# A change to a kernel

A Trainium2 kernel in Tile for eight cores. Each change is traced through the code before it is run; then its result is given, and at the end why.

## The inputs

From the reference program:

~~~python
kernel_name = 'mk_flamingo_gated_d1_seqx_r8_808dc8'
~~~

The reference program's inputs, by name, type and shape, before any split over the cores:

~~~text
x: bfloat16 [2, 512, 128]
ctx_1024: bfloat16 [2, 32, 128]
g_xattn: bfloat16 [1]
g_ffn: bfloat16 [1]
L0_xattn_Wq: bfloat16 [128, 128]
L0_xattn_bq: bfloat16 [128]
L0_xattn_Wk: bfloat16 [128, 128]
L0_xattn_bk: bfloat16 [128]
L0_xattn_Wv: bfloat16 [128, 128]
L0_xattn_bv: bfloat16 [128]
L0_xattn_Wo: bfloat16 [128, 128]
L0_ffn_Wg: bfloat16 [8, 128]
L0_ffn_W1: bfloat16 [8, 128, 512]
L0_ffn_b1: bfloat16 [8, 512]
L0_ffn_W2: bfloat16 [8, 512, 128]
L0_ffn_b2: bfloat16 [8, 128]
~~~

## The kernel

This version passes the check below.

~~~python
import numpy as np
import ml_dtypes
from concourse import mybir
import concourse.bass as bass
BF = mybir.dt.bfloat16
F32 = mybir.dt.float32
U32 = mybir.dt.uint32
ACT = mybir.ActivationFunctionType
ALU = mybir.AluOpType
AX = mybir.AxisListType
ENG = mybir.EngineType
def input_shard_spec():
    return {
        "x": (("core_a",), ("core_b", "hbm"), None),
        "ctx_1024": (("core_a",), None, None),
    }
def kernel(tc, ins, outs):
    with tc.sbuf_pool(name="sb", bufs=1) as sb, tc.psum_pool(name="ps", bufs=1) as ps:
        body(tc, ins, outs, sb, ps)
def body(tc, ins, outs, sb, ps):
    nc = tc.nc
    out = outs[0]
    x, ctx = ins["x"], ins["ctx_1024"]
    Wq, Wk, Wv, Wo = (ins["L0_xattn_" + n] for n in ("Wq", "Wk", "Wv", "Wo"))
    bq, bk, bv = (ins["L0_xattn_" + n] for n in ("bq", "bk", "bv"))
    Wg, W1, b1, W2, b2 = (ins["L0_ffn_" + n] for n in ("Wg", "W1", "b1", "W2", "b2"))
    V, A, P, T, SY = nc.vector, nc.scalar, nc.gpsimd, nc.tensor, nc.sync
    every = [sb.tile([128, 512], BF, name="every%d" % h) for h in range(2)]
    with tc.manual_schedule(engines={ENG.PE, ENG.Activation, ENG.DVE, ENG.Pool, ENG.SP}):
        def S(shape, dt, name):
            return sb.tile(shape, dt, name=name)
        def bank(n, dt, name):
            return ps.tile([128, 512 if dt == F32 else 1024], dt, name=name, offset=2048 * n)
        def mm(o, l, r, start, stop):
            return T.matmul(o, l, r, start=start, stop=stop, skip_group_check=True)
        x_sb = S([128, 128], BF, "x_sb")
        ctx_sb = S([128, 128], BF, "ctx_sb")
        wk_sb, wq_sb, wv_sb, wo_sb = (S([128, 128], BF, n) for n in ("wk_sb", "wq_sb", "wv_sb", "wo_sb"))
        bkc, bqc, bvc = (S([128, 1], BF, n) for n in ("bkc", "bqc", "bvc"))
        gc = S([128, 2], BF, "gc")
        BR = S([128, 512], BF, "BR")
        wg_sb = S([128, 128], BF, "wg_sb")
        b2s = S([128, 128], BF, "b2s")
        w1_sb = S([128, 8, 512], BF, "w1_sb")
        w2_sb = S([128, 8, 4, 128], BF, "w2_sb")
        dummy = S([128, 512], BF, "dummy")
        ident = S([128, 128], BF, "ident")
        perm = S([128, 2, 16, 4], BF, "perm")
        mask16 = S([128, 16], BF, "mask16")
        em = S([128, 4, 16], BF, "em")
        Gx = S([128, 128], BF, "Gx")
        eps, one = S([128, 1], F32, "eps"), S([128, 1], F32, "one")
        A.preload_act_table_set("natural_log_exp_and_others")
        V.memset(dummy[:], 0.0)
        V.memset(ident[:], 0.0)
        V.memset(perm[:], 0.0)
        V.memset(mask16[:], 1.0)
        V.memset(em[:], 1.0)
        V.memset(eps[:], 1e-5)
        V.memset(one[:], 1.0)
        V.memset(ctx_sb[32:64, :], 0.0)
        V.memset(ctx_sb[64:128, :], 0.0)
        V.memset(BR[:], 0.0)
        V.memset(wg_sb[:], 0.0)
        V.memset(b2s[:], 0.0)
        V.memset(Gx[:], 0.0)
        SY.dma_start(out=x_sb[:], in_=x[0])
        SY.dma_start(out=wk_sb[:], in_=Wk[:, :])
        SY.dma_start(out=ctx_sb[0:32, :], in_=ctx[0])
        SY.dma_start(out=wq_sb[:], in_=Wq[:, :])
        SY.dma_start(out=bkc[:], in_=bk[:].unsqueeze(1))
        SY.dma_start(out=bqc[:], in_=bq[:].unsqueeze(1))
        SY.dma_start(out=wv_sb[:], in_=Wv[:, :])
        SY.dma_start(out=gc[:, 0:1], in_=ins["g_xattn"][:].unsqueeze(0).to_broadcast([128, 1]))
        SY.dma_start(out=gc[:, 1:2], in_=ins["g_ffn"][:].unsqueeze(0).to_broadcast([128, 1]))
        SY.dma_start(out=wo_sb[:], in_=Wo[:, :])
        SY.dma_start(out=wg_sb[0:8, :], in_=Wg[:, :])
        SY.dma_start(out=BR[0:8, :], in_=b1[:, :])
        SY.dma_start(out=bvc[:], in_=bv[:].unsqueeze(1))
        for e in range(0, 8, 2):
            SY.dma_start(out=w1_sb[:, e:e + 2, :], in_=W1[e:e + 2].rearrange("e h i -> h e i"))
        SY.dma_start(out=b2s[0:8, :], in_=b2[:, :])
        for e in range(0, 8, 2):
            SY.dma_start(out=w2_sb[:, e:e + 2], in_=W2[e:e + 2].rearrange("e (p c) h -> p e c h", c=4))
        P.affine_select(out=ident[:], in_=ident[:], compare_op=ALU.not_equal, fill=1.0, base=0,
                        pattern=[[-1, 128]], channel_multiplier=1)
        P.affine_select(out=perm[:], in_=perm[:], compare_op=ALU.not_equal, fill=1.0, base=0,
                        pattern=[[-4, 2], [-8, 16], [-1, 4]], channel_multiplier=1)
        permf = perm[:].rearrange("p h a b -> p (h a b)")
        P.affine_select(out=mask16[:], in_=mask16[:], compare_op=ALU.is_ge, fill=0.0, base=0,
                        pattern=[[-8, 16]], channel_multiplier=1)
        P.affine_select(out=mask16[:], in_=mask16[:], compare_op=ALU.is_ge, fill=0.0, base=7,
                        pattern=[[8, 16]], channel_multiplier=-1)
        kmask = S([128, 16, 32], BF, "kmask")
        P.tensor_copy(kmask[:], mask16[:].unsqueeze(2).to_broadcast([128, 16, 32]))
        P.affine_select(out=em[:], in_=em[:], compare_op=ALU.is_ge, fill=0.0, base=0,
                        pattern=[[128, 4], [-32, 16]], channel_multiplier=1)
        P.affine_select(out=em[:], in_=em[:], compare_op=ALU.is_ge, fill=0.0, base=31,
                        pattern=[[-128, 4], [32, 16]], channel_multiplier=-1)
        ef = S([128, 4, 16, 8], BF, "ef")
        for j in range(4):
            P.tensor_copy(ef[:, j], em[:, j].unsqueeze(2).to_broadcast([128, 16, 8]))
        tgx, tgf = S([128, 1], F32, "tgx"), S([128, 1], F32, "tgf")
        P.tensor_scalar(tgx[:], gc[:, 0:1], 30.0, None, op0=ALU.min)
        P.tensor_scalar(tgf[:], gc[:, 1:2], 30.0, None, op0=ALU.min)
        cent = S([128, 128], BF, "cent")
        V.tensor_scalar(cent[:], ident[:], -1.0 / 128, None, op0=ALU.add)
        iota = S([128, 8], F32, "iota")
        P.iota(iota[:], pattern=[[1, 8]], base=0, channel_multiplier=0, allow_small_or_imprecise_dtypes=True)
        wb = bank(7, F32, "wb")
        def warm(k, n=512):
            for _ in range(k):
                mm(wb[:, 0:n], dummy[:, 0:128], dummy[:, 0:n], True, True)
        def sel(r, n):
            return ident[:, r:r + 1].to_broadcast([128, n])
        b1v = BR[:].rearrange("e (p c) -> e p c", c=4)
        hp = {}
        hbank = (5, 6, 7, 2, 3, 0, 4, 1)
        def prefill(e, cs=(0, 1, 2, 3)):
            first = e not in hp
            if first:
                hp[e] = bank(hbank[e], F32, "hp%d" % e)
            for c in cs:
                mm(hp[e][:, 128 * c:128 * c + 128], b1v[:, :, c], sel(e, 128), first and c == cs[0], False)
        warm(4)
        warm(2, 128)
        st1 = S([128, 6], F32, "st1")
        V.bn_stats(st1[:], x_sb[:])
        mv1 = S([128, 2], F32, "mv1")
        V.bn_aggr(mv1[:], st1[:])
        ln1 = S([128, 1], F32, "ln1")
        r1 = S([128, 1], BF, "r1")
        xc = S([128, 128], BF, "xc")
        V.tensor_scalar(xc[:], x_sb[:], mv1[:, 0:1], None, op0=ALU.subtract)
        t0 = bank(0, BF, "t0")
        T.transpose(t0[:, 0:128], wk_sb[:], ident[:])
        warm(1, 128)
        t1 = bank(3, BF, "t1")
        T.transpose(t1[:, 0:128], ctx_sb[:], ident[:])
        wkT = S([128, 128], BF, "wkT")
        A.activation(ln1[:], mv1[:, 1:2], ACT.Ln, bias=eps[:])
        A.copy(wkT[:], t0[:, 0:128])
        A.activation(r1[:], ln1[:], ACT.Exp, scale=-0.5)
        t3 = bank(1, F32, "t3")
        mm(t3[:, 0:128], xc[:], permf, True, True)
        warm(2, 128)
        t2 = bank(2, BF, "t2")
        T.transpose(t2[:, 0:128], wq_sb[:], ident[:])
        ctxT = S([128, 4, 32], BF, "ctxT")
        V.tensor_copy(ctxT[:], t1[:, 0:32].unsqueeze(1).to_broadcast([128, 4, 32]))
        wqT = S([128, 128], BF, "wqT")
        V.tensor_copy(wqT[:], t2[:, 0:128])
        xcT = S([128, 128], BF, "xcT")
        A.copy(xcT[:], t3[:, 0:128])
        kt = bank(0, F32, "kt")
        mm(kt[:, 0:32], wkT[:], ctxT[:, 0], True, True)
        rb = bank(4, F32, "rb")
        mm(rb[:, 0:128], r1[:].to_broadcast([128, 128]), permf, True, True)
        warm(3, 128)
        ktb = S([128, 32], BF, "ktb")
        A.activation(ktb[:], kt[:, 0:32], ACT.Identity, bias=bkc[:])
        rbs = S([128, 128], F32, "rbs")
        A.copy(rbs[:], rb[:, 0:128])
        q0 = bank(1, F32, "q0")
        mm(q0[:, 0:128], wqT[:], xcT[:], True, True)
        warm(3, 128)
        KB = S([128, 16, 32], BF, "KB")
        KBf = KB[:].rearrange("p h m -> p (h m)")
        def mask_k(i):
            V.tensor_tensor(KB[:, 8 * i:8 * i + 8], ktb[:].unsqueeze(1).to_broadcast([128, 8, 32]),
                            kmask[:, 8 * i:8 * i + 8], op=ALU.mult)
        mask_k(0)
        qT = S([128, 128], BF, "qT")
        V.tensor_tensor(qT[:], q0[:, 0:128], rbs[:], op=ALU.mult)
        mask_k(1)
        sA, sB = bank(2, F32, "sA"), bank(3, F32, "sB")
        sTA, sTB = bank(0, F32, "sTA"), bank(4, F32, "sTB")
        bqb = bqc[:].to_broadcast([128, 128])
        nm = S([128, 16], BF, "nm")
        pT = S([128, 512], BF, "pT")
        v4 = bank(6, F32, "v4")
        v4b = S([128, 128], BF, "v4b")
        A.activation(tgx[:], tgx[:], ACT.Exp, scale=2.0)
        for i, s in enumerate((sA, sB)):
            mm(s[:, 0:256], bqb, KBf[:, 256 * i:256 * i + 256], True, False)
            mm(s[:, 0:256], qT[:], KBf[:, 256 * i:256 * i + 256], False, True)
            if i == 0:
                t5 = bank(5, BF, "t5")
                T.transpose(t5[:, 0:128], wv_sb[:], ident[:])
                wvT = S([128, 128], BF, "wvT")
                A.copy(wvT[:], t5[:, 0:128])
            V.tensor_reduce(nm[:, 8 * i:8 * i + 8], s[:, 0:256].rearrange("p (h m) -> p h m", h=8), AX.X, ALU.max,
                            negate=True)
        for i, s in enumerate((sTA, sTB)):
            for j in range(2):
                k = 256 * i + 128 * j
                mm(s[:, 128 * j:128 * j + 128], KBf[:, k:k + 128], bqb, j == 0, False)
                mm(s[:, 128 * j:128 * j + 128], KBf[:, k:k + 128], qT[:], False, False)
                if i == 1 and j == 0:
                    mm(v4[:, 0:128], ctxT[:].rearrange("p j m -> p (j m)"), wvT[:], True, True)
        A.activation(tgx[:], tgx[:], ACT.Ln, bias=one[:])
        A.activation(tgx[:], tgx[:], ACT.Exp, scale=-1.0)
        A.copy(v4b[:], v4[:, 0:128])
        VB = S([128, 4, 128], BF, "VB")
        V.tensor_tensor(VB[:], v4b[:].unsqueeze(1).to_broadcast([128, 4, 128]),
                        ef[:].rearrange("p j h d -> p j (h d)"), op=ALU.mult)
        P.tensor_scalar(tgx[:], tgx[:], -2.0, 1.0, op0=ALU.mult, op1=ALU.add)
        for i, s in enumerate((sTA, sTB)):
            for h in range(8):
                p = 32 * (h % 4)
                T.matmul(s[p:p + 32, 128 * (h // 4):128 * (h // 4) + 128],
                         nm[:, 8 * i + h:8 * i + h + 1].to_broadcast([128, 32]), ident[:], start=False, stop=True,
                         tile_position=(0, p), skip_group_check=True)
            A.activation(pT[:, 256 * i:256 * i + 256], s[:, 0:256], ACT.Exp, scale=8 ** -0.5)
        xw = bank(5, F32, "xw")
        xtp, wgp, wop = xw[:, 384:512], xw[:, 0:64].bitcast(BF), xw[:, 128:384]
        T.transpose(wgp, wg_sb[:], ident[:])
        mm(xtp, x_sb[:], permf, True, False)
        mm(wop[:, 0:128], wo_sb[:], cent[:], False, False)
        mm(wop[:, 128:256], wo_sb[:], ident[:], False, False)
        wgT = S([128, 8], BF, "wgT")
        V.tensor_copy(wgT[:], wgp[:, 0:8])
        xT = S([128, 128], BF, "xT")
        prefill(2)
        x2c, x2r = bank(0, F32, "x2c"), bank(1, F32, "x2r")
        V.memset(x2c[:, 128:129], (128 * 1e-5) ** 0.5)
        A.activation(tgf[:], tgf[:], ACT.Exp, scale=2.0)
        smp, otp = bank(2, F32, "smp"), bank(3, F32, "otp")
        cw, b1c = S([128, 8], BF, "cw"), S([128, 8], F32, "b1c")
        for j in range(4):
            mm(smp[:, 0:128], ef[:, j].rearrange("p h d -> p (h d)"), pT[:, 128 * j:128 * j + 128], j == 0, j == 3)
        mm(v4[:, 256:264], cent[:], wgT[:], False, True)
        mm(v4[:, 272:280], b1v[:, :, 0], ident[:, 0:8], False, True)
        for j in range(4):
            mm(otp[:, 0:128], VB[:, j], pT[:, 128 * j:128 * j + 128], j == 0, j == 3)
        woT = S([128, 264], BF, "woT")
        V.tensor_scalar(woT[:, 0:256], wop[:, 0:256], tgx[:], None, op0=ALU.mult)
        V.tensor_copy(xT[:], xtp)
        V.tensor_copy(cw[:], v4[:, 256:264])
        lsm = S([128, 128], F32, "lsm")
        A.activation(lsm[:], smp[:, 0:128], ACT.Ln)
        rsm = S([128, 128], F32, "rsm")
        A.activation(rsm[:], lsm[:], ACT.Exp, scale=-1.0)
        A.activation(tgf[:], tgf[:], ACT.Ln, bias=one[:])
        A.activation(tgf[:], tgf[:], ACT.Exp, scale=-1.0)
        P.tensor_scalar(tgf[:], tgf[:], -2.0, 1.0, op0=ALU.mult, op1=ALU.add)
        hg = S([128, 1], F32, "hg")
        P.tensor_scalar(hg[:], tgf[:], 0.5, None, op0=ALU.mult)
        prefill(6)
        mm(v4[:, 264:272], wo_sb[:], cw[:], False, True)
        V.tensor_scalar(woT[:, 256:264], v4[:, 264:272], tgx[:], None, op0=ALU.mult)
        bvb = bvc[:].to_broadcast([128, 128])
        x2t = x2r[:, 256:384]
        mm(x2c[:, 0:128], xT[:], cent[:], True, False)
        mm(x2r[:, 0:128], xT[:], ident[:], True, False)
        mm(x2r[:, 128:136], xT[:], cw[:], False, False)
        mm(x2t, cent[:], xT[:], False, False)
        mm(x2c[:, 0:128], bvb, woT[:, 0:128], False, False)
        mm(x2t, woT[:, 0:128], bvb, False, False)
        prefill(3, (0, 1))
        mm(x2r[:, 0:136], bvb, woT[:, 128:264], False, False)
        oT = S([128, 128], BF, "oT")
        V.tensor_tensor(oT[:], otp[:, 0:128], rsm[:], op=ALU.mult)
        V.tensor_copy(b1c[:], v4[:, 272:280])
        mm(x2c[:, 0:128], oT[:], woT[:, 0:128], False, True)
        mm(x2r[:, 0:136], oT[:], woT[:, 128:264], False, False)
        mm(x2t, woT[:, 0:128], oT[:], False, True)
        prefill(3, (2, 3))
        sq = S([128, 129], F32, "sq")
        ss = S([128, 1], F32, "ss")
        A.activation(sq[:], x2c[:, 0:129], ACT.Square, accum_out=ss[:])
        lg = S([128, 8], F32, "lg")
        V.tensor_copy(lg[:], x2r[:, 128:136])
        x2ts = S([128, 128], F32, "x2ts")
        V.tensor_copy(x2ts[:], x2t)
        top = S([128, 8], F32, "top")
        V.max(top[:], lg[:])
        x2s = S([128, 128], F32, "x2s")
        V.tensor_copy(x2s[:], x2r[:, 0:128])
        ln2 = S([128, 1], F32, "ln2")
        r2 = S([128, 1], BF, "r2")
        A.activation(ln2[:], ss[:], ACT.Ln, scale=1.0 / 128)
        A.activation(r2[:], ln2[:], ACT.Exp, scale=-0.5)
        A.preload_act_table_set("gelu_and_others")
        prefill(0)
        prefill(5, (1, 2, 3))
        rb2 = hp[5][:, 0:128]
        mm(rb2, r2[:].to_broadcast([128, 128]), ident[:], False, True)
        prefill(1)
        prefill(4)
        idx = S([128, 8], U32, "idx")
        V.max_index(idx[:], top[:], lg[:])
        dl, dr = S([128, 1], F32, "dl"), S([128, 1], F32, "dr")
        V.tensor_scalar(dl[:], top[:, 0:1], top[:, 1:2], -0.5, op0=ALU.subtract, op1=ALU.mult)
        idf = S([128, 2], F32, "idf")
        V.tensor_copy(idf[:], idx[:, 0:2])
        xmT = S([128, 128], BF, "xmT")
        V.tensor_tensor(xmT[:], rb2, x2ts[:], op=ALU.mult)
        V.tensor_tensor(dr[:], dl[:], r2[:], op=ALU.mult)
        m1, md, ms, G0, G = (S([128, 8], F32, n) for n in ("m1", "md", "ms", "G0", "G"))
        V.tensor_scalar(m1[:], iota[:], idf[:, 0:1], None, op0=ALU.is_equal)
        V.scalar_tensor_tensor(md[:], iota[:], idf[:, 1:2], m1[:], op0=ALU.is_equal, op1=ALU.subtract)
        V.scalar_tensor_tensor(ms[:], iota[:], idf[:, 1:2], m1[:], op0=ALU.is_equal, op1=ALU.add)
        th = S([128, 1], F32, "th")
        A.activation(th[:], dr[:], ACT.Tanh)
        V.scalar_tensor_tensor(G0[:], md[:], th[:], ms[:], op0=ALU.mult, op1=ALU.add)
        V.tensor_scalar(G[:], G0[:], hg[:], None, op0=ALU.mult)
        V.tensor_scalar(Gx[:, 0:8], G0[:], hg[:], None, op0=ALU.mult)
        hT = {}
        def up(e):
            w1v = w1_sb[:, e, :].rearrange("k (p c) -> k p c", c=4)
            for c in range(4):
                mm(hp[e][:, 128 * c:128 * c + 128], w1v[:, :, c], xmT[:], False, c == 3)
            hT[e] = S([128, 512], BF, "hT%d" % e)
            A.activation(hT[e][:], hp[e][:], ACT.Gelu)
        acc = {}
        mine = S([128, 128], BF, "mine")
        ob = {}
        def exp(e):
            ob[e] = bank(hbank[e if e < 7 else 0], F32, "o%d" % e)
            for c in range(4):
                mm(ob[e][:, 0:128], hT[e][:, 128 * c:128 * c + 128], w2_sb[:, e, c], c == 0, c == 3)
        def gate(e, k):
            na = S([128, 128], F32, "acc%d" % e)
            V.scalar_tensor_tensor(na[:], ob[e][:, 0:128], G[:, e:e + 1], acc[k][:], op0=ALU.mult, op1=ALU.add)
            acc[k] = na
        V.tensor_copy(rb2, b1c[:, 5:6].to_broadcast([128, 128]))
        GT, b2c = S([128, 128], BF, "GT"), S([128, 128], F32, "b2c")
        acc["a"], acc["b"] = x2s, b2c
        up(0)
        up(1)
        prefill(7)
        up(2)
        up(3)
        exp(0)
        up(4)
        ob[1] = bank(hbank[1], F32, "o1")
        gtp = ob[1][:, 448:512].bitcast(BF)
        T.transpose(gtp, Gx[:], ident[:])
        gate(0, "a")
        for c in range(4):
            mm(ob[1][:, 0:128], hT[1][:, 128 * c:128 * c + 128], w2_sb[:, 1, c], c == 0, c == 3)
        V.tensor_copy(GT[:], gtp)
        gate(1, "a")
        up(5)
        exp(2)
        gate(2, "a")
        b2p = ob[0][:, 128:256]
        mm(b2p, GT[:], b2s[:], False, True)
        V.tensor_copy(b2c[:], b2p)
        up(6)
        exp(3)
        gate(3, "a")
        up(7)
        for e, k in ((4, "a"), (5, "b"), (6, "a"), (7, "b")):
            exp(e)
            gate(e, k)
        V.tensor_tensor(mine[:], acc["a"][:], acc["b"][:], op=ALU.add)
    with tc.collective(replica_groups=[list(range(8))], shared_outs=[e[:] for e in every], sems=2) as cc:
        for h in range(2):
            n = cc.remote_dma_broadcast_einops(every[h][:], mine[64 * h:64 * h + 64, :], remote_sem=cc.sems[h],
                                               repeat="R (a b) f -> S (R a) (b f)", sizes={"b": 4})
        for h in range(2):
            cc.wait_inc(cc.sems[h], n, acquire=[every[h][:]])
    of = out[:, :, :].flatten().rearrange("(p h f) -> h p f", p=128, h=2)
    nc.sync.dma_start(out=of[0], in_=every[0][:])
    nc.scalar.dma_start(out=of[1], in_=every[1][:])
~~~

## The check

Each version is built for the chip and then run in the instruction-level simulator with its race detector on. The run must end, and the outputs must be finite and agree with the reference within bounds. A version can fail by a data race, a semaphore race, a deadlock, NaN or inf, wrong values, a read of memory that it has not written, or a refusal by the build. The simulator fills memory that was never written with NaN and refuses most reads of bytes that still belong to an earlier tile. Tile gives a tile its slot at its first write; tiles of one tag take their slots in the order in which the code first writes them, while other ready work may be reordered; a deadlock over slots is found when the kernel is built.

## Change 1, to the kernel above

~~~diff
--- before.py
+++ after.py
@@ -114,14 +114,15 @@
         def sel(r, n):
             return ident[:, r:r + 1].to_broadcast([128, n])
         b1v = BR[:].rearrange("e (p c) -> e p c", c=4)
-        hp = {}
-        hbank = (5, 6, 7, 2, 3, 0, 4, 1)
+        hbank = (4, 7, 0, 3, 6, 2, 5, 1)
+        groups = ((0, 1), (2, 3, 4), (5, 6), (7,))
+        allb = ps.tile([128, 8, 512], F32, name="allb", offset=0)
+        hp = {e: allb[:, b] for e, b in enumerate(hbank)}
+        started = set()
         def prefill(e, cs=(0, 1, 2, 3)):
-            first = e not in hp
-            if first:
-                hp[e] = bank(hbank[e], F32, "hp%d" % e)
             for c in cs:
-                mm(hp[e][:, 128 * c:128 * c + 128], b1v[:, :, c], sel(e, 128), first and c == cs[0], False)
+                mm(hp[e][:, 128 * c:128 * c + 128], b1v[:, :, c], sel(e, 128), e not in started, False)
+                started.add(e)
         warm(4)
         warm(2, 128)
         st1 = S([128, 6], F32, "st1")
@@ -221,7 +222,7 @@
         wgT = S([128, 8], BF, "wgT")
         V.tensor_copy(wgT[:], wgp[:, 0:8])
         xT = S([128, 128], BF, "xT")
-        prefill(2)
+        prefill(1)
         x2c, x2r = bank(0, F32, "x2c"), bank(1, F32, "x2r")
         V.memset(x2c[:, 128:129], (128 * 1e-5) ** 0.5)
         A.activation(tgf[:], tgf[:], ACT.Exp, scale=2.0)
@@ -235,8 +236,8 @@
             mm(otp[:, 0:128], VB[:, j], pT[:, 128 * j:128 * j + 128], j == 0, j == 3)
         woT = S([128, 264], BF, "woT")
         V.tensor_scalar(woT[:, 0:256], wop[:, 0:256], tgx[:], None, op0=ALU.mult)
+        V.tensor_copy(cw[:], v4[:, 256:264])
         V.tensor_copy(xT[:], xtp)
-        V.tensor_copy(cw[:], v4[:, 256:264])
         lsm = S([128, 128], F32, "lsm")
         A.activation(lsm[:], smp[:, 0:128], ACT.Ln)
         rsm = S([128, 128], F32, "rsm")
@@ -246,7 +247,7 @@
         P.tensor_scalar(tgf[:], tgf[:], -2.0, 1.0, op0=ALU.mult, op1=ALU.add)
         hg = S([128, 1], F32, "hg")
         P.tensor_scalar(hg[:], tgf[:], 0.5, None, op0=ALU.mult)
-        prefill(6)
+        prefill(0)
         mm(v4[:, 264:272], wo_sb[:], cw[:], False, True)
         V.tensor_scalar(woT[:, 256:264], v4[:, 264:272], tgx[:], None, op0=ALU.mult)
         bvb = bvc[:].to_broadcast([128, 128])
@@ -257,7 +258,7 @@
         mm(x2t, cent[:], xT[:], False, False)
         mm(x2c[:, 0:128], bvb, woT[:, 0:128], False, False)
         mm(x2t, woT[:, 0:128], bvb, False, False)
-        prefill(3, (0, 1))
+        prefill(5, (1, 2))
         mm(x2r[:, 0:136], bvb, woT[:, 128:264], False, False)
         oT = S([128, 128], BF, "oT")
         V.tensor_tensor(oT[:], otp[:, 0:128], rsm[:], op=ALU.mult)
@@ -265,7 +266,7 @@
         mm(x2c[:, 0:128], oT[:], woT[:, 0:128], False, True)
         mm(x2r[:, 0:136], oT[:], woT[:, 128:264], False, False)
         mm(x2t, woT[:, 0:128], oT[:], False, True)
-        prefill(3, (2, 3))
+        prefill(5, (3,))
         sq = S([128, 129], F32, "sq")
         ss = S([128, 1], F32, "ss")
         A.activation(sq[:], x2c[:, 0:129], ACT.Square, accum_out=ss[:])
@@ -282,12 +283,13 @@
         A.activation(ln2[:], ss[:], ACT.Ln, scale=1.0 / 128)
         A.activation(r2[:], ln2[:], ACT.Exp, scale=-0.5)
         A.preload_act_table_set("gelu_and_others")
-        prefill(0)
-        prefill(5, (1, 2, 3))
+        prefill(6)
+        prefill(3)
+        prefill(4)
         rb2 = hp[5][:, 0:128]
         mm(rb2, r2[:].to_broadcast([128, 128]), ident[:], False, True)
-        prefill(1)
-        prefill(4)
+        prefill(2)
+        prefill(7)
         idx = S([128, 8], U32, "idx")
         V.max_index(idx[:], top[:], lg[:])
         dl, dr = S([128, 1], F32, "dl"), S([128, 1], F32, "dr")
@@ -311,13 +313,17 @@
             w1v = w1_sb[:, e, :].rearrange("k (p c) -> k p c", c=4)
             for c in range(4):
                 mm(hp[e][:, 128 * c:128 * c + 128], w1v[:, :, c], xmT[:], False, c == 3)
-            hT[e] = S([128, 512], BF, "hT%d" % e)
-            A.activation(hT[e][:], hp[e][:], ACT.Gelu)
+        def gelu(g):
+            h = S([128, len(g), 512], BF, "hT%d" % g[0])
+            b, st = hbank[g[0]], hbank[g[1]] - hbank[g[0]] if len(g) > 1 else 1
+            A.activation(h[:], allb[:, b:b + st * (len(g) - 1) + 1:st], ACT.Gelu)
+            for i, e in enumerate(g):
+                hT[e] = h[:, i]
         acc = {}
         mine = S([128, 128], BF, "mine")
         ob = {}
         def exp(e):
-            ob[e] = bank(hbank[e if e < 7 else 0], F32, "o%d" % e)
+            ob[e] = hp[e if e < 7 else 0]
             for c in range(4):
                 mm(ob[e][:, 0:128], hT[e][:, 128 * c:128 * c + 128], w2_sb[:, e, c], c == 0, c == 3)
         def gate(e, k):
@@ -329,30 +335,27 @@
         acc["a"], acc["b"] = x2s, b2c
         up(0)
         up(1)
-        prefill(7)
+        gelu(groups[0])
         up(2)
         up(3)
+        up(4)
+        gelu(groups[1])
+        up(5)
         exp(0)
-        up(4)
-        ob[1] = bank(hbank[1], F32, "o1")
-        gtp = ob[1][:, 448:512].bitcast(BF)
+        gtp = hp[1][:, 448:512].bitcast(BF)
         T.transpose(gtp, Gx[:], ident[:])
         gate(0, "a")
-        for c in range(4):
-            mm(ob[1][:, 0:128], hT[1][:, 128 * c:128 * c + 128], w2_sb[:, 1, c], c == 0, c == 3)
+        exp(1)
         V.tensor_copy(GT[:], gtp)
         gate(1, "a")
-        up(5)
-        exp(2)
-        gate(2, "a")
-        b2p = ob[0][:, 128:256]
+        up(6)
+        gelu(groups[2])
+        up(7)
+        gelu(groups[3])
+        b2p = hp[0][:, 128:256]
         mm(b2p, GT[:], b2s[:], False, True)
         V.tensor_copy(b2c[:], b2p)
-        up(6)
-        exp(3)
-        gate(3, "a")
-        up(7)
-        for e, k in ((4, "a"), (5, "b"), (6, "a"), (7, "b")):
+        for e, k in ((2, "a"), (3, "b"), (4, "a"), (5, "b"), (6, "a"), (7, "b")):
             exp(e)
             gate(e, k)
         V.tensor_tensor(mine[:], acc["a"][:], acc["b"][:], op=ALU.add)
~~~

### Trace

1. The hunks, in order.
   - `hbank` becomes (4,7,0,3,6,2,5,1). A single PSUM tile `allb` [128, 8, 512] F32 at offset 0 replaces the per-expert `hp%d` tiles, `hp[e]` is a view of one bank, and `started` replaces `first`.
   - `prefill(2)` becomes `prefill(1)` (bank 7).
   - The copies to `cw` and `xT` swap.
   - `prefill(6)` becomes `prefill(0)` (bank 4).
   - `prefill(3, ...)` becomes `prefill(5, (1, 2))` and then `(3,)` (bank 2).
   - The late prefills become 6, 3, 4, `rb2`, 2, 7 (banks 5, 3, 6, 2, 0, 1).
   - `gelu(g)` runs one activation over several banks, `hT[e]` is a slice of its output, and `ob[e]` becomes `hp[...]`.
   - The tail order of up, gelu, exp and gate changes; `b2p` and `gtp` become views of `hp`.

2. Sizes and indices. `allb` is 8 × 512 × 4 = 16384 bytes per partition, all of PSUM. Group (0,1) has banks 4 and 7: step 3, slice 4:8:3. Group (2,3,4) has banks 0, 3, 6: slice 0:7:3. Group (5,6) has banks 2 and 5: slice 2:6:3. Group (7,) has bank 1: slice 1:2:1. Shapes match `h` [128, len(g), 512]. ScalarE reads PSUM legally, and the Trainium skill allows one instruction to read several PSUM banks. The `hT` bytes total the same as before.

3. Written-bits of the prefills. For expert 5, the first call has c=1: `e not in started` is true, so start is True and bank 2's bits clear. Columns 128:512 are then set by c=1, 2, 3. `rb2`, columns 0:128, is written with start False onto clear bits, so it overwrites. `V.tensor_copy(rb2, b1c[:, 5:6]...)` later seeds those columns with bits already set, and `up(5)` adds. The Trainium skill's PSUM page says VectorE writes leave the bits alone, so the sum is right. Other experts start at c=0, and their `up` adds.

4. Are the old contents of each bank finished by data order when its prefill comes? Bank 7 held `wb`, whose warms are earlier. Bank 4 held `sTB`, read by the Exp into `pT`. Bank 2 held `smp`, read by the Ln into `lsm`. Bank 5 held `xw`, last read by the `xT` copy. Bank 3 held `otp`, read for `oT`. Bank 6 held `v4`, last read for `b1c`. Banks 0 and 1 held `x2c` and `x2r`, last read for `sq` and `x2s`. Taken bank by bank, every reader is printed before the writer.

5. The tail. `exp(0)` writes `hp[0]` after `gelu(groups[0])` has read banks 4 and 7. `gtp` is transposed into bank 7 columns 448:512, then `exp(1)` starts at columns 0:128: bits clear, data stays, and `GT` reads it. `b2p` is bank 4 columns 128:256 with start False; `exp(0)` cleared those bits, so it overwrites. `b2c` is copied before `gate(3, "b")`, its first reader. `exp(7)` reuses bank 4 after `gate(0)` and the `b2c` copy. Each gate uses its own `G` column, and eight terms reach `mine`. The arithmetic closes. The `cw`/`xT` swap moves only two independent DVE copies.

6. The lifetime of `allb` as one tile. When does it take its bytes? Its first write is `prefill(1)`, `mm(hp[1][...], ...)`. A slot is given at first write and covers offset 0 to 16384, not bank 7 alone. Which tiles in that range still have accesses to come?
   - `xw`, bank 5: `V.tensor_scalar(woT[:, 0:256], wop...)` and `V.tensor_copy(xT[:], xtp)` follow `prefill(1)` in the code.
   - `v4`, bank 6: written earlier by `mm(v4[:, 0:128], ...)`; `mm(v4[:, 256:264], ...)`, `mm(v4[:, 272:280], ...)` and `mm(v4[:, 264:272], ...)` come later on PE, and the `b1c` copy reads it later still.

   So `v4` cannot be released before PE instructions placed after `prefill(1)`. The body is under `tc.manual_schedule` with PE among its engines, so PE keeps the written order. `prefill(1)` needs the slot, the slot needs `v4` released, and `v4` needs PE to pass `prefill(1)`. That is a cycle.

7. Does the other direction give a way out? `x2c` (bank 0), `x2r` (1), `smp` (2) and `otp` (3) are first written after `prefill(1)`: `V.memset(x2c[:, 128:129], ...)` comes directly after it. They lie inside `allb`. `allb` is read until the `gate(7, "b")` accumulation, which depends on `xmT`, hence on `x2ts`, hence on `x2r`. If `x2c` and `x2r` wait for `allb` to be released, that is a second cycle, whatever becomes of `v4`.

8. Could overlapping tiles at fixed offsets be allowed while both live, with order kept only by bytes touched? The earlier code had many tiles at one offset: `t0`, `kt`, `sTA`, `x2c` and `hp5` in bank 0. Each one's last access precedes the next one's first write, so they never live together. Quantities sharing a bank at one time were views of one tile: `wgp`, `xtp`, `wop` in `xw`; `rb2` in `hp[5]`; `b2p` in `ob[0]`; `gtp` in `ob[1]`. The new tile is the first to span others while they live. If only bytes touched were ordered, steps 3 to 5 show that values would come out right; the lines of the pool that decide this are not printed.

9. Races. Same-bank accesses of different engines through `allb` are accesses within one tensor, which Tile orders by bank. The Gelu over banks 0, 3, 6 runs beside `up(5)` in bank 2, a different bank. No unordered pair is found. The exchange at the end is untouched.

10. Weighing. Arithmetic, bits, strides and bank succession all close. The remaining fault is step 6: a tile the size of PSUM takes its slot while `v4` and `xw` are live, and step 7 adds a second cycle for tiles born inside it. By the slot rule it holds on every schedule and would be met at the build. The forecast is a deadlock over slots, with a pass as the alternative if fixed offsets may alias freely.

Verdict before the run: it deadlocks (chance of passing: 36 in 100).

### Result

The version deadlocked.

~~~text
concourse.bass_interp.DeadlockException: Deadlock detected!
Tile allb_189 (needed by I-306, InstMatmult from kernel.py::35) is waiting for a slot of tag 'offset=0 bytes=16384 bufs=1 align_bytes=32' of pool 'ps' (bufs=1); live tiles on the bytes of that tag's free slots: v4_252, xw_298.
If tiles on the same bytes must be live at the same time, give one of them other bytes, for example with offset= or a larger ring window.
Core 0, ins I-307, InstMatmult from kernel.py::35 deadlocked waiting for instruction I-306, InstMatmult from kernel.py::35 to start in instruction I-307
Core 0, ins I-308, InstMatmult from kernel.py::35 deadlocked waiting for instruction I-307, InstMatmult from kernel.py::35 to start in instruction I-308
Core 0, ins I-312, InstMemset from kernel.py::227 deadlocked waiting for instruction I-306, InstMatmult from kernel.py::35 to start in instruction I-312
~~~

## Trying a fix

Step 6 found it: allb_189 takes 16384 bytes at prefill(1), I-306, while v4_252 and xw_298 are live, and v4 needs later PE matmuls. A repair must also remove step 7's cycle; here bank() is to hand out views of allb, leaving one tile.

~~~diff
--- before.py
+++ after.py
@@ -30,6 +30,7 @@
         def S(shape, dt, name):
             return sb.tile(shape, dt, name=name)
+        allb = ps.tile([128, 8, 512], F32, name="allb", offset=0)
         def bank(n, dt, name):
-            return ps.tile([128, 512 if dt == F32 else 1024], dt, name=name, offset=2048 * n)
+            return allb[:, n] if dt == F32 else allb[:, n].bitcast(BF)
         def mm(o, l, r, start, stop):
             return T.matmul(o, l, r, start=start, stop=stop, skip_group_check=True)
@@ -117,5 +118,4 @@
         hbank = (4, 7, 0, 3, 6, 2, 5, 1)
         groups = ((0, 1), (2, 3, 4), (5, 6), (7,))
-        allb = ps.tile([128, 8, 512], F32, name="allb", offset=0)
         hp = {e: allb[:, b] for e, b in enumerate(hbank)}
         started = set()
~~~

With one PSUM tile, first written by the warm matmuls, no slot wait remains. Every bank keeps its physical place, its order of writes and its written-bits; successive users are ordered as accesses within one tensor. The total stays 16384 bytes per partition. New risks are the BF view of a whole bank and the tracking of the stepped Gelu reads. The same bitcast already serves smaller slices, so a pass is likely. Chance of passing: 86 in 100.

The patched version passed the check.

The run confirms that, with `bank()` handing out views of `allb`, the build finds no slot cycle and the check passes; the patched version was not run on a chip. The patch cures the fault and keeps every hunk's purpose, giving up only separate tiles per bank. Another place, untested, is to move every prefill behind the `x2s` copy, which would give up the early prefills.

## Why change 1 failed

The rule that decides the case is the slot rule in the check text: a tile takes its whole byte range at its first write. Tiles placed by offset that overlap get their first writes in program order, each waiting for the last use of the tiles written earlier on its bytes.

The kernel before the change kept each PSUM tile within one bank, with the last access of each printed before the first write of the next tile in that bank.

On a chip. The build stops while the instructions are being ordered, so no program exists and nothing reaches a chip.

The trace in hindsight. The forecast was right, and step 6 decided it. Step 8's doubt, whether tiles at fixed offsets may share bytes while both are live, is settled: they may not. The message's last line is the `x2c` memset of step 7, line 227. It waits for I-306 to start, because the first writes of overlapping tiles keep program order. DVE keeps its written order too, so the two later reads of `xw`, `V.tensor_scalar(woT[:, 0:256], wop...)` and `V.tensor_copy(xT[:], xtp)`, queue behind that memset, and `xw` cannot be released either. Step 7's further wait, for the last use of `allb`, is not reached; the patched version lacks both, since `x2c`, `x2r`, `xw` and `v4` are views of `allb`. The pass also agrees with the bank-by-bank succession of step 4: once the users of a bank share one tile, Tile orders a later write after the earlier reads of that bank by the order in which the code writes them.

To carry over. When a change replaces fixed-offset tiles by one tile spanning several of them, list every older tile in its byte range still accessed after the new tile's first write, and check whether those accesses depend on that write, by data or by queueing behind it on an in-order engine. List also every tile first written in that range before the new tile's last use, and check whether that last use depends on it.
